# A change to a kernel

A Trainium2 kernel in raw Bass. Each change is traced through the code before it is run; then its result is given, and at the end why.

## The kernel

This version passes the check below. Parts that the changes do not touch are left out, as marked.

~~~python
from contextlib import ExitStack
import concourse.bass as bass
from concourse import mybir
F32 = mybir.dt.float32
F16 = mybir.dt.float16
ALU = mybir.AluOpType
ACT = mybir.ActivationFunctionType
AX = mybir.AxisListType
P = 128
HALF = P // 2
def sandwich(nc, x, Wk, Wq, Wv, Wo, bo, W_r, W_k, W_v, mu_r, mu_k, out):
    B, L, A = x.shape
    H, HS, M, ITERS = 16, 16, 64, 6
    KB = A // P
    HB = H // KB
    PAIRS, PB = H // 2, H // 2 // KB
    CH = 512
    NC, NT = L // CH, CH // P
    DEN = L // M
    TM = P // DEN
    EPS = 1e-5
    QSCALE = HS ** -0.5
    assert HS * HB == P and M == HALF and NC == 4 and NT == 4
    ctx = ExitStack()
    with ctx:
        def sb(name, shape, dt=F32, c=ctx):
            return c.enter_context(nc.sbuf_tensor(name, shape, dt))
        def sem(name):
            return ctx.enter_context(nc.semaphore(name))
        bank = [ctx.enter_context(nc.psum_tensor(f"bank{i}", [P, 512], F32)) for i in range(2)]
        wide = [ctx.enter_context(nc.psum_tensor(f"wide{i}", [P, 1024], F32)) for i in range(2)]
        acc = [ctx.enter_context(nc.psum_tensor(f"acc{i}", [P, 512], F32)) for i in range(2)]
        lm_dram = nc.dram_tensor("landmarks", [B, P, 4 * KB * M], F16).ap()
        zt_dram = nc.dram_tensor("inverse", [B, P, PAIRS * M], F32).ap()
# ... lines 35 to 51 left out
        wkT = sb("wkT", [P, KB, A])
# ... lines 53 to 60 left out
        NCONST = 17
        NW = 7 + 1 + 2
        part1 = ctx.enter_context(ExitStack())
        GR = 4
        ROWS = range(GR)
        NTL = NC * NT
# ... lines 67 to 80 left out
        X = [sb(f"X{s}", [P, PAIRS, M], c=part1) for s in ROWS]
        XT = [sb(f"XT{s}", [P, PAIRS, M], c=part1) for s in ROWS]
# ... lines 83 to 90 left out
        XS, ZS, SS = 64.0, 16.0, 16.0
# ... lines 92 to 116 left out
        STATS = ([("st", 0), ("st", 1)] + [k for s in range(2, GR) for k in (("pw", s - 2), ("st", s))]
# ... lines 118 to 126 left out
        def pm(t):
            return t.rearrange("p (a m) -> p a m", a=PAIRS)
        def of(steps, i, *key):
            return i * len(steps) + steps.index(key) + 1
# ... lines 131 to 133 left out
        xin = [sb(f"xin{i}", [P, NT, A], c=part2) for i in range(2)]
# ... lines 135 to 140 left out
        vv = sb("vv", [P, L // P, A], c=part2)
# ... lines 142 to 163 left out
        x2T = [sb(f"x2T{i}", [P, KB, CH + 1], c=part2) for i in range(2)]
        dx = sb("dx", [P, KB, CH], c=part2)
        xrT = sb("xrT", [P, KB, CH], c=part2)
        xkT = sb("xkT", [P, KB, CH], c=part2)
        sg = sb("sg", [P, NT, A], c=part2)
        ka = sb("ka", [P, KB, CH], c=part2)
        ob = [sb(f"ob{i}", [P, NT, A], c=part2) for i in range(2)]
        held = {e: sem(f"held_{n}") for e, n in ((nc.sync.engine, "sp"), (nc.vector.engine, "dve"), (nc.gpsimd.engine, "pool"), (nc.tensor.engine, "pe"))}
        def hold(eng):
            eng.sem_inc(held[eng.engine], 1)
        class Norm:
            def __init__(self, name, copies=1):
                self.st = sb(name + "_st", [P, NT, 6], c=part2)
                self.mv = [sb(f"{name}_mv{i}", [P, NT, 2], c=part2) for i in range(copies)]
                self.ln = sb(name + "_ln", [P, NT], c=part2)
                self.rstd = [sb(f"{name}_rstd{i}", [P, NT], c=part2) for i in range(copies)]
                self.stats_made = sem(name + "_stats")
                self.mv_made = sem(name + "_mv")
                self.ln_made = sem(name + "_ln")
                self.rstd_made = sem(name + "_rstd")
                self.applied = sem(name + "_applied")
                self.copies = copies
            def stats(self, dve, src, g, c):
                dve.wait_ge(self.mv_made, g)
                for t in range(NT):
                    ins = nc.vector.bn_stats(self.st[:, t, :], src[:, t, :])
                ins.then_inc(self.stats_made, 1)
                dve.wait_ge(self.stats_made, g + 1)
                if not (isinstance(g, int) and g < self.copies):
                    dve.wait_ge(self.applied, g + 1 - self.copies)
                hold(dve)
                for t in range(NT):
                    ins = nc.vector.bn_aggr(self.mv[c % self.copies][:, t, :], self.st[:, t, :])
                ins.then_inc(self.mv_made, 1)
            def root(self, act, g, c):
                act.wait_ge(self.rstd_made, g)
                act.wait_ge(self.mv_made, g + 1)
                nc.scalar.activation(self.ln[:, :], self.mv[c % self.copies][:, :, 1], ACT.Ln,
                                     bias=EPS).then_inc(self.ln_made, 1)
                act.wait_ge(self.ln_made, g + 1)
                nc.scalar.activation(self.rstd[c % self.copies][:, :], self.ln[:, :], ACT.Exp,
                                     scale=-0.5).then_inc(self.rstd_made, 1)
            def apply(self, dve, dst, src, g, c):
                dve.wait_ge(self.rstd_made, g + 1)
                k = c % self.copies
                for t in range(NT):
                    ins = nc.vector.tensor_scalar(dst[:, t, :], src[:, t, :], self.mv[k][:, t, 0:1],
                                                  self.rstd[k][:, t:t + 1], ALU.subtract, ALU.mult)
                ins.then_inc(self.applied, 1)
        norm_x = Norm("norm_x", 2)
# ... lines 214 to 217 left out
        x_in = [sem(f"x_in{i}") for i in range(2)]
        xhat_read = sem("xhat_read")
        bank_full = [sem(f"bank{i}_full") for i in range(2)]
        bank_drained = [sem(f"bank{i}_drained") for i in range(2)]
        wide_full = [sem(f"wide{i}_full") for i in range(2)]
        wide_drained = [sem(f"wide{i}_drained") for i in range(2)]
        acc_full = [sem(f"acc{i}_full") for i in range(2)]
        acc_drained = [sem(f"acc{i}_drained") for i in range(2)]
# ... lines 226 to 246 left out
        carry = sem("carry")
        dx_made = sem("dx_made")
        xr_made = sem("xr_made")
        xk_scaled = sem("xk_scaled")
        xk_made = sem("xk_made")
# ... lines 252 to 258 left out
        NEXT = ("X", "XA", "R", "A", "B1", "B2", "C1", "C2", "M", "F")
        PRO = [("X", 0), ("X", 1), ("XA", 0), ("R", 0), ("XA", 1), ("A", 0), ("X", 2), ("B1", 0), ("R", 1),
               ("B2", 0), ("XA", 2), ("C1", 0), ("A", 1), ("C2", 0), ("X", 3), ("B1", 1), ("R", 2), ("B2", 1),
               ("XA", 3), ("C1", 1), ("A", 2), ("C2", 1), ("B1", 2), ("R", 3), ("B2", 2), ("C1", 2), ("A", 3),
               ("C2", 2), ("B1", 3), ("B2", 3), ("C1", 3), ("C2", 3), ("M", 0),
               ("F", 0), ("F", 1), ("F", 2), ("F", 3)]
        BODY = [("W", 0), ("D", 0), ("E", 0), ("V", 0), ("X", 0), ("H", 0), ("D", 1), ("O", 0), ("XA", 0),
                ("E", 1), ("OA", 0), ("R", 0), ("X", 1), ("N", 0), ("XA", 1), ("A", 0), ("B1", 0), ("H", 1),
                ("NA", 0), ("B2", 0), ("T", 0), ("D", 2), ("O", 1), ("C1", 0), ("R", 1), ("OA", 1), ("X", 2),
                ("G1", 0), ("C2", 0), ("E", 2), ("N", 1), ("XA", 2), ("A", 1), ("B1", 1), ("H", 2), ("NA", 1),
                ("B2", 1), ("G2", 0), ("T", 1), ("D", 3), ("O", 2), ("C1", 1), ("GA", 0), ("R", 2), ("OA", 2),
                ("X", 3), ("G1", 1), ("C2", 1), ("E", 3), ("N", 2), ("XA", 3), ("A", 2), ("B1", 2), ("H", 3),
                ("NA", 2), ("B2", 2), ("G2", 1), ("T", 2), ("O", 3), ("C1", 2), ("GA", 1), ("R", 3), ("OA", 3),
                ("A", 3), ("C2", 2), ("B1", 3), ("G1", 2), ("B2", 3), ("N", 3), ("C1", 3), ("NA", 3),
                ("C2", 3), ("M", 0), ("F", 0), ("T", 3), ("G2", 2), ("F", 1), ("GA", 2), ("G1", 3), ("F", 2),
                ("G2", 3), ("GA", 3), ("F", 3)]
        LAST = [k for k in BODY if k[0] not in NEXT]
        USES = {"X": (0, 0, 0), "R": (1, 0, 0), "A": (2, 0, 1), "B1": (0, 1, 0), "B2": (0, 1, 0), "C1": (0, 1, 0), "C2": (0, 1, 0), "M": (1, 0, 0),
                "F": (0, 2, 0), "W": (1, 0, 1), "V": (1, 0, 0), "D": (1, 0, 0), "E": (0, 2, 0), "H": (1, 0, 1),
                "O": (1, 0, 0), "N": (0, 0, 0), "XA": (0, 0, 0), "OA": (0, 0, 0), "NA": (0, 0, 0), "GA": (0, 0, 0),
                "T": (1, 0, 0), "G1": (2, 0, 0), "G2": (1, 0, 0)}
        class Use:
            def __init__(self, counts):
                self.bank, self.wide, self.acc = counts
        def uses(stages, start):
            at, n = {}, list(start)
            for key in stages:
                at[key] = Use(n)
                n = [a + b for a, b in zip(n, USES[key[0]])]
            return at, n
        _, pro_n = uses(PRO, (0, 0, 0))
        _, body_n = uses(BODY, (0, 0, 0))
        def part2_program(eng, stage):
            at, _ = uses(PRO, (0, 0, 0))
            for key in PRO:
                if key[0] in stage:
                    stage[key[0]](at, 0, key[1])
            with eng.Fori(0, B - 1) as b:
                base = [p + b * n for p, n in zip(pro_n, body_n)]
                at, _ = uses(BODY, base)
                for key in BODY:
                    if key[0] in stage:
                        stage[key[0]](at, b + 1 if key[0] in NEXT else b, key[1])
            base = [p + (B - 1) * n for p, n in zip(pro_n, body_n)]
            at, _ = uses(LAST, base)
            for key in LAST:
                if key[0] in stage:
                    stage[key[0]](at, B - 1, key[1])
        def older(b, c):
            return b * NC + max(c - 1, 0)
        @block.sync
        def _(sp):
# ... lines 311 to 340 left out
            sp.wait_ge(setup2, 6)
            def load_bd(dst, lo, key, b, done):
                n = 2 if lo else 1
                src = lm_dram[bass.ds(b, 1)].rearrange("a p (t w k m) -> p (a t) w k m", t=2, w=2, k=KB)
                for h in range(HB):
                    r = slice(h * HS, (h + 1) * HS)
                    for t in range(n):
                        sp.dma_start(dst[r, t, :, h, :], src[r, t, key, :, :]).then_inc(done, 16)
            def stage_X(at, b, c):
                if c == 0:
                    if not isinstance(b, int):
                        sp.wait_ge(m3_max, b)
                        hold(sp)
                    load_bd(kA_bd, False, 1, b, kA_bd_in)
                    if isinstance(b, int):
                        load_bd(q_bd, True, 0, b, q_bd_in)
                if not (isinstance(b, int) and c < 2):
                    sp.wait_ge(norm_x.applied, b * NC + c - 1)
                    hold(sp)
                src = x[bass.ds(b, 1), c * CH:(c + 1) * CH, :].rearrange("a (t p) n -> p (a t) n", p=P)
                sp.dma_start(xin[c % 2][:, :, :], src).then_inc(x_in[c % 2], 16)
            def stage_F(at, b, c):
                if c:
                    return
                if not isinstance(b, int):
                    sp.wait_ge(k_bd_free, b)
                    sp.wait_ge(zt_free, b)
                    hold(sp)
                load_bd(kE_bd, True, 1, b, kE_bd_in)
                sp.dma_start(zt[:, :, :].rearrange("p a m -> p (a m)"),
                             zt_dram[bass.ds(b, 1)].rearrange("a p n -> p (a n)")).then_inc(zt_in, 16)
            def stage_W(at, b, c):
                if not isinstance(b, int):
                    sp.wait_ge(q_bd_free, b + 1)
                    hold(sp)
                    load_bd(q_bd, True, 0, b + 1, q_bd_in)
            def stage_E(at, b, c):
                sp.wait_ge(xm_made, older(b, c))
                hold(sp)
                src = x[bass.ds(b, 1), c * CH:(c + 1) * CH, :].rearrange("a (t p) n -> p (a t) n", p=P)
                sp.dma_start(xres[c % 2][:, :, :], src).then_inc(res_in[c % 2], 16)
            def stage_GA(at, b, c):
                sp.wait_ge(fin_made, b * NC + c + 1)
                hold(sp)
                dst = out[bass.ds(b, 1), c * CH:(c + 1) * CH, :].rearrange("a (t p) n -> p (a t) n", p=P)
                sp.dma_start(dst, ob[c % 2][:, :, :]).then_inc(fin_out[c % 2], 16)
            part2_program(sp, {"X": stage_X, "F": stage_F, "W": stage_W, "E": stage_E, "GA": stage_GA})
            for i in range(2):
                sp.wait_ge(fin_out[i], 16 * B * NC // 2)
        @block.gpsimd
        def _(pool):
            g = nc.gpsimd
            g.memset(ident[:, :], 0.0).then_inc(const_made, 1)
# ... lines 394 to 397 left out
            g.memset(neg_sel[:, :, :], 0.0).then_inc(const_made, 1)
            pool.wait_ge(const_made, 6)
            g.affine_select(out=ident[:, :], in_=ident[:, :], compare_op=ALU.not_equal, fill=1.0, base=0,
                            pattern=[[-1, P]], channel_multiplier=1).then_inc(const_made, 1)
            o = M - TM
            g.affine_select(out=pool_w[:, :], in_=pool_w[:, :], compare_op=ALU.is_ge, fill=0.0, base=DEN * o,
                            pattern=[[-DEN, 2 * M - TM]], channel_multiplier=1).then_inc(const_made, 1)
            pool.wait_ge(const_made, 8)
            g.affine_select(out=pool_w[:, :], in_=pool_w[:, :], compare_op=ALU.is_ge, fill=0.0,
                            base=DEN - 1 - DEN * o, pattern=[[DEN, 2 * M - TM]],
                            channel_multiplier=-1).then_inc(const_made, 1)
            g.affine_select(out=head_mask[:, :], in_=head_mask[:, :], compare_op=ALU.is_ge, fill=0.0, base=0,
                            pattern=[[-HS, HB]], channel_multiplier=1).then_inc(const_made, 1)
            pool.wait_ge(const_made, 10)
            g.affine_select(out=head_mask[:, :], in_=head_mask[:, :], compare_op=ALU.is_ge, fill=0.0,
                            base=HS - 1, pattern=[[HS, HB]], channel_multiplier=-1).then_inc(const_made, 1)
# ... lines 414 to 424 left out
            g.memset(ones4[0:PB, :], 1.0).then_inc(const_made, 1)
            pool.wait_ge(const_made, 7)
            g.tensor_tensor(eye[:, :], ident[:, 0:M], ident[:, M:P], ALU.add).then_inc(const_made, 1)
            for s in ROWS:
                for t in (XT_bd, ST_bd, ZT_bd):
                    g.memset(t[s][:, :, :, :], 0.0).then_inc(p_zero, 1)
            pool.wait_ge(p_pe, len(pe_steps) * B // GR)
            pool.wait_ge(p_dve, len(dve_steps) * B // GR)
            pool.wait_ge(lm_out, 16 * B)
            pool.wait_ge(zt_out, 16 * B)
            g.memset(q_bd[:, :, :, :, :], 0.0).then_inc(setup2, 1)
            g.memset(kA_bd[:, :, :, :, :], 0.0).then_inc(setup2, 1)
# ... lines 437 to 439 left out
            g.memset(m1T[:, :], 0.0).then_inc(setup2, 1)
            def stage_OA(at, b, c):
                n = b * NC + c
                pool.wait_ge(res_in[c % 2], 16 * (b * 2 + c // 2 + 1))
                pool.wait_ge(norm_y.applied, n + 1)
                pool.wait_ge(fin_made, b * NC + max(c - 2, 0))
                g.tensor_tensor(xm[c % 3][:, :, :], yy[:, :, :], xres[c % 2][:, :, :],
                                ALU.add).then_inc(xm_made, 1)
            def stage_GA(at, b, c):
                pool.wait_ge(norm_f.applied, b * NC + c + 1)
                g.tensor_tensor(ob[c % 2][:, :, :], ob[c % 2][:, :, :], xm[c % 3][:, :, :],
                                ALU.add).then_inc(fin_made, 1)
            part2_program(pool, {"OA": stage_OA, "GA": stage_GA})
        @block.scalar
        def _(act):
            sc = nc.scalar
            nc.scalar.preload_act_table_set("natural_log_exp_and_others")
            for w, dst in enumerate([wrT, wkT, wvT]):
                act.wait_ge(wT_full, w + 1)
                sc.activation(dst[:, :, :], wide[w % 2][:, 0:KB * A].rearrange("p (k n) -> p k n", k=KB),
                              ACT.Copy).then_inc(wT_drained, 1)
            act.wait_ge(p_zero, 3 * GR)
            with act.Fori(0, B // GR) as i:
# ... lines 463 to 467 left out
                for s in ROWS:
                    act.wait_ge(p_pe, of(pe_steps, i, "lT", s))
                    sc.activation(xlT[s][:, :, :], pb[s][1][:, 0:KB * M].rearrange("p (k m) -> p k m", k=KB),
                                  ACT.Copy).then_inc(p_act, 1)
                for s in ROWS:
                    act.wait_ge(p_pe, of(pe_steps, i, "qk", s))
                    qk = pb[s][0][:, 0:2 * KB * M].rearrange("p (a k m) -> p a k m", a=2, k=KB)
                    sc.activation(qlT[s][:, 0, :, :], qk[:, 0, :, :], ACT.Copy, scale=QSCALE).then_inc(p_act, 1)
                    sc.activation(qlT[s][:, 1, :, :], qk[:, 1, :, :], ACT.Copy).then_inc(p_act, 1)
                    act.wait_ge(p_act, of(act_steps, i, "kl", s))
# ... lines 478 to 491 left out
                def high(name, it, s, dst, src, scale):
                    act.wait_ge(p_pe, of(pe_steps, i, name, it, s))
                    sc.activation(dst[s][:, :, 0, :], pm(src), ACT.Copy, scale=scale).then_inc(p_act, 1)
# ... lines 495 to 518 left out
            act.wait_ge(zt_out, 16 * B)
            def stage_X(at, b, c):
                if not (isinstance(b, int) and c < 2):
                    act.wait_ge(norm_x.applied, b * NC + c - 1)
                norm_x.root(act, b * NC + c, c)
            def stage_R(at, b, c):
                u, a = at["R", c].bank, at["R", c].acc
                for k in range(KB):
                    act.wait_ge(bank_full[k], u + 1)
                    sc.activation(xT[:, k, :], bank[k][:, :], ACT.Copy).then_inc(bank_drained[k], 1)
            def stage_A(at, b, c):
                u, a = at["A", c].bank, at["A", c].acc
                span = slice(c * CH, (c + 1) * CH)
                for k in range(KB):
                    act.wait_ge(bank_full[k], u + 1)
                    sc.activation(qh[:, k, span], bank[k][:, :], ACT.Copy, scale=QSCALE).then_inc(q_hi, 1)
                for k in range(KB):
                    act.wait_ge(acc_full[k], a + 1)
                    sc.activation(kh[:, k, span], acc[k][:, :], ACT.Copy).then_inc(k_hi, 1)
            def stage_F(at, b, c):
                u = at["F", 0].wide
                for t in range(c * NT, (c + 1) * NT):
                    act.wait_ge(wide_full[t % 2], u + t // 2 + 1)
                    if t >= 2:
                        act.wait_ge(e3_read, b * (NC * NT - 1) + t - 1)
                    sc.activation(e3[t % 2][:, :], wide[t % 2][:, :], ACT.Exp).then_inc(wide_drained[t % 2], 1)
            def stage_W(at, b, c):
                a = at["W", 0].acc
                act.wait_ge(acc_full[0], a + 1)
                sc.activation(uT[:, :], acc[0][:, 0:KB * P], ACT.Copy).then_inc(acc_drained[0], 1)
                act.wait_ge(acc_full[1], a + 1)
                sc.activation(rs3[:, :], acc[1][:, 0:256], ACT.Copy).then_inc(acc_drained[1], 1)
            def stage_V(at, b, c):
                u = at["V", 0].bank
                for j in range(2):
                    r = slice(j * HALF, (j + 1) * HALF)
                    act.wait_ge(bank_full[j], u + 1)
                    act.wait_ge(setup2, 6)
                    sc.activation(wbd[r, :, j, :], bank[j][r, 0:PAIRS * HS].rearrange("p (a d) -> p a d", a=PAIRS),
                                  ACT.Copy).then_inc(bank_drained[j], 1)
            def stage_D(at, b, c):
                u = at["D", c]
                for j in range(2):
                    act.wait_ge(bank_full[j], u.bank + 1)
                    sc.activation(m1T[0:H, j * 256:(j + 1) * 256], bank[j][0:H, 0:256],
                                  ACT.Copy).then_inc(bank_drained[j], 1)
            def stage_E(at, b, c):
                u = at["E", c]
                for j in range(PAIRS // 2):
                    act.wait_ge(wide_full[j % 2], u.wide + j // 2 + 1)
                    sc.activation(p1[:, 2 * j:2 * j + 2, :], wide[j % 2][:, :].rearrange("p (a n) -> p a n", a=2),
                                  ACT.Exp).then_inc(wide_drained[j % 2], 1)
            def stage_H(at, b, c):
                u, n = at["H", c].bank, b * NC + c
                for k in range(KB):
                    act.wait_ge(bank_full[k], u + 1)
                    act.wait_ge(acc_drained[k], at["H", c].acc)
                    sc.activation(rc[:, k, :], bank[k][:, :], ACT.Ln).then_inc(bank_drained[k], 1)
                    act.wait_ge(bank_drained[k], u + 1)
                    sc.activation(rc[:, k, :], rc[:, k, :], ACT.Exp, scale=-1.0).then_inc(rc_made, 1)
            def stage_O(at, b, c):
                u, n = at["O", c].bank, b * NC + c
                norm_y.root(act, n, c)
            def stage_N(at, b, c):
                norm_m.root(act, b * NC + c, c)
            def stage_T(at, b, c):
                u, n = at["T", c].bank, b * NC + c
                act.wait_ge(carry, n)
                act.wait_ge(xk_made, older(b, c))
                for k in range(KB):
                    act.wait_ge(bank_full[k], u + 1)
                    sc.activation(x2T[c % 2][:, k, 1:CH + 1], bank[k][:, :], ACT.Copy).then_inc(bank_drained[k], 1)
            def stage_G1(at, b, c):
                u, n = at["G1", c].bank, b * NC + c
                act.wait_ge(norm_f.stats_made, n)
                for j in range(2):
                    act.wait_ge(bank_full[j], u + 1)
                    sc.activation(sg[:, 2 * j:2 * j + 2, :], bank[j][:, :].rearrange("p (t n) -> p t n", t=2),
                                  ACT.Exp, scale=-1.0).then_inc(bank_drained[j], 1)
                for k in range(KB):
                    act.wait_ge(bank_full[k], u + 2)
                    sc.activation(ka[:, k, :], bank[k][:, :], ACT.Relu).then_inc(bank_drained[k], 1)
                for k in range(KB):
                    act.wait_ge(bank_drained[k], u + 2)
                ins = sc.activation(ka[:, :, :], ka[:, :, :], ACT.Square)
                ins.then_inc(ka_made, 1)
                for j in range(2):
                    act.wait_ge(bank_drained[j], u + 1)
                sc.activation(sg[:, :, :], sg[:, :, :], ACT.Ln, bias=1.0).then_inc(sg_ln, 1)
                act.wait_ge(sg_ln, n + 1)
                sc.activation(sg[:, :, :], sg[:, :, :], ACT.Exp, scale=-1.0).then_inc(sg_made, 1)
            def stage_G2(at, b, c):
                n = b * NC + c
                act.wait_ge(norm_f.applied, n)
                norm_f.root(act, n, c)
            part2_program(act, {"X": stage_X, "R": stage_R, "A": stage_A, "V": stage_V, "D": stage_D, "F": stage_F, "W": stage_W, "E": stage_E, "H": stage_H, "O": stage_O, "N": stage_N, "T": stage_T, "G1": stage_G1,
                                "G2": stage_G2})
        @block.vector
        def _(dve):
# ... lines 618 to 629 left out
                def done(*k):
                    dve.wait_ge(p_dve, of(dve_steps, i, *k))
# ... lines 632 to 683 left out
                def low(hi_key, dst, src, scale):
                    dve.wait_ge(p_act, of(act_steps, i, *hi_key))
                    v.scalar_tensor_tensor(out=dst[:, :, 1, :], in0=src, scalar=scale, in1=dst[:, :, 0, :],
                                           op0=ALU.mult, op1=ALU.subtract).then_inc(p_dve, 1)
                def blocks(lo_key, dst, src):
                    done(*lo_key)
                    for j in range(2):
                        r = slice(j * HALF, (j + 1) * HALF)
                        ins = v.tensor_copy(dst[r, :, :, j * M:(j + 1) * M], src[r, :, :, :])
                    ins.then_inc(p_dve, 1)
# ... lines 694 to 739 left out
            dve.wait_ge(zt_out, 16 * B)
            def stage_X(at, b, c):
                dve.wait_ge(x_in[c % 2], 16 * (b * 2 + c // 2 + 1))
                norm_x.stats(dve, xin[c % 2], b * NC + c, c)
            def stage_XA(at, b, c):
                if not (isinstance(b, int) and c < 2):
                    dve.wait_ge(xhat_read, b * NC + c - 1)
                norm_x.apply(dve, xhat[c % 2], xin[c % 2], b * NC + c, c)
            def stage_A(at, b, c):
                u, n = at["A", c], b * NC + c
                span = slice(c * CH, (c + 1) * CH)
                for k in range(KB):
                    dve.wait_ge(q_hi, n * KB + k + 1)
                    v.scalar_tensor_tensor(out=ql[:, k, span], in0=bank[k][:, :], scalar=QSCALE, in1=qh[:, k, span],
                                           op0=ALU.mult, op1=ALU.subtract).then_inc(bank_drained[k], 1)
                for k in range(KB):
                    dve.wait_ge(k_hi, n * KB + k + 1)
                    v.tensor_tensor(kl[:, k, span], acc[k][:, :], kh[:, k, span],
                                    ALU.subtract).then_inc(acc_drained[k], 1)
                for j in range(2):
                    dve.wait_ge(bank_full[j], u.bank + 2)
                    v.tensor_copy(vv[:, c * NT + 2 * j:c * NT + 2 * j + 2, :],
                                  bank[j][:, :].rearrange("p (t n) -> p t n", t=2)).then_inc(bank_drained[j], 1)
            def row_maxima(at, b, c, half):
                u = at[f"B{half + 1}", c]
                for j in (2 * half, 2 * half + 1):
                    dve.wait_ge(wide_full[j % 2], u.wide + 1)
                    v.tensor_reduce(m3[:, 2 * j:2 * j + 2, c], wide[j % 2][:, :].rearrange("p (a n) -> p a n", a=2),
                                    AX.X, ALU.max).then_inc(wide_drained[j % 2], 1)
            def token_maxima(at, b, c, half):
                u = at[f"C{half + 1}", c]
                for t in (2 * half, 2 * half + 1):
                    dve.wait_ge(wide_full[t % 2], u.wide + 1)
                    v.tensor_reduce(m1[:, c * NT + t, :], wide[t % 2][:, :].rearrange("p (h m) -> p h m", h=H),
                                    AX.X, ALU.max).then_inc(wide_drained[t % 2], 1)
            def stage_M(at, b, c):
                u = at["M", 0]
                dve.wait_ge(wide_drained[1], u.wide)
                v.tensor_reduce(m3m[:, :], m3[:, :, :], AX.X, ALU.max).then_inc(m3_max, 1)
                for k in range(KB):
                    dve.wait_ge(bank_full[k], u.bank + 1)
                    v.scalar_tensor_tensor(out=nmax[0:PB, k, :, :],
                                           in0=bank[k][0:PB, 0:P].unsqueeze(1).to_broadcast([PB, PB, P]), scalar=-1.0,
                                           in1=ident[0:PB, 0:PB].unsqueeze(2).to_broadcast([PB, PB, P]),
                                           op0=ALU.mult, op1=ALU.mult).then_inc(bank_drained[k], 1)
            def stage_W(at, b, c):
                u = at["W", 0].bank
                dve.wait_ge(bank_full[1], u + 1)
                v.reciprocal(rr3[:, :], bank[1][:, 0:PAIRS]).then_inc(bank_drained[1], 1)
                dve.wait_ge(bank_full[0], u + 1)
                dve.wait_ge(bank_drained[1], u + 1)
                for j in range(2):
                    r = slice(j * HALF, (j + 1) * HALF)
                    ins = v.tensor_tensor(un[r, :, :],
                                          bank[0][r, 0:KB * P].rearrange("p (a h d) -> p a h d", h=2, d=HS)[:, :, j, :],
                                          rr3[r, :].unsqueeze(2).to_broadcast([HALF, PAIRS, HS]), ALU.mult)
                ins.then_inc(bank_drained[0], 1)
            def stage_H(at, b, c):
                a, n = at["H", c].acc, b * NC + c
                for k in range(KB):
                    dve.wait_ge(acc_full[k], a + 1)
                    dve.wait_ge(rc_made, n * KB + k + 1)
                    v.tensor_tensor(oT[:, k, :], acc[k][:, :], rc[:, k, :], ALU.mult).then_inc(acc_drained[k], 1)
            def stage_O(at, b, c):
                u, n = at["O", c].bank, b * NC + c
                dve.wait_ge(xm_made, n)
                for j in range(2):
                    dve.wait_ge(bank_full[j], u + 1)
                    v.tensor_tensor(yy[:, 2 * j:2 * j + 2, :], bank[j][:, :].rearrange("p (t n) -> p t n", t=2),
                                    bo_all[:, :].unsqueeze(1).to_broadcast([P, 2, A]),
                                    ALU.add).then_inc(bank_drained[j], 1)
                for j in range(2):
                    dve.wait_ge(bank_drained[j], u + 1)
                norm_y.stats(dve, yy, n, c)
            def stage_OA(at, b, c):
                norm_y.apply(dve, yy, yy, b * NC + c, c)
            def stage_N(at, b, c):
                n = b * NC + c
                dve.wait_ge(xm_made, n + 1)
                norm_m.stats(dve, xm[c % 3], n, c)
            def stage_NA(at, b, c):
                dve.wait_ge(x2h_read, b * NC + c)
                norm_m.apply(dve, x2h, xm[c % 3], b * NC + c, c)
            def stage_T(at, b, c):
                u, n = at["T", c].bank, b * NC + c
                dve.wait_ge(xk_made, n)
                if c == 0:
                    v.memset(x2T[0][:, :, 0:1], 0.0).then_inc(carry, 1)
                else:
                    v.tensor_copy(x2T[c % 2][:, :, 0:1], x2T[(c + 1) % 2][:, :, CH:CH + 1]).then_inc(carry, 1)
                dve.wait_ge(carry, n + 1)
                for k in range(KB):
                    dve.wait_ge(bank_drained[k], u + 1)
                cur, prev = x2T[c % 2][:, :, 1:CH + 1], x2T[c % 2][:, :, 0:CH]
                v.tensor_tensor(dx[:, :, :], cur, prev, ALU.subtract).then_inc(dx_made, 1)
                dve.wait_ge(dx_made, n + 1)
                for w, dst, made in ((0, xrT, xr_made), (1, xkT, xk_made)):
                    for k in range(KB):
                        ins = v.scalar_tensor_tensor(out=dst[:, k, :], in0=dx[:, k, :], scalar=mu[:, w, k:k + 1],
                                                     in1=x2T[c % 2][:, k, 0:CH], op0=ALU.mult, op1=ALU.add)
                    ins.then_inc(made, 1)
            def stage_G2(at, b, c):
                u, n = at["G2", c].bank, b * NC + c
                dve.wait_ge(sg_made, n + 1)
                dve.wait_ge(fin_out[c % 2], 16 * (b * 2 + c // 2))
                for j in range(2):
                    dve.wait_ge(bank_full[j], u + 1)
                    v.tensor_tensor(ob[c % 2][:, 2 * j:2 * j + 2, :], bank[j][:, :].rearrange("p (t n) -> p t n", t=2),
                                    sg[:, 2 * j:2 * j + 2, :], ALU.mult).then_inc(bank_drained[j], 1)
                for j in range(2):
                    dve.wait_ge(bank_drained[j], u + 1)
                norm_f.stats(dve, ob[c % 2], n, c)
            def stage_GA(at, b, c):
                norm_f.apply(dve, ob[c % 2], ob[c % 2], b * NC + c, c)
            part2_program(dve, {"X": stage_X, "XA": stage_XA, "OA": stage_OA, "NA": stage_NA, "GA": stage_GA, "A": stage_A, "B1": lambda at, b, c: row_maxima(at, b, c, 0),
# ... lines 855 to 859 left out
        def _(pe):
# ... lines 861 to 873 left out
            def heads(dst, left, right, sem_value=None):
                for a in range(PAIRS):
                    for j in range(2):
                        r = slice(j * HALF, (j + 1) * HALF)
                        ins = mm(dst[r, a * M:(a + 1) * M], left[r, a, :], right(r, a), start=True, stop=True)
                return ins
            pe.wait_ge(eyes_made, 4)
            def product(dst, left, right, added=()):
                for a in range(PAIRS):
                    terms = [(l(a), r) for l, r in added]
                    terms += [(left[:, a, 0, :], right[:, a, 0, :]), (left[:, a, 0, :], right[:, a, 1, :]),
                              (left[:, a, 1, :], right[:, a, 0, :])]
                    for n, (l, r) in enumerate(terms):
                        ins = mm(dst[:, a * M:(a + 1) * M], l, r, start=(n == 0), stop=(n == len(terms) - 1))
                return ins
# ... lines 889 to 953 left out
            def stage_R(at, b, c):
                u, n = at["R", c], b * NC + c
                pe.wait_ge(norm_x.applied, n + 1)
                for k in range(KB):
                    pe.wait_ge(bank_drained[k], u.bank)
                    for t in range(NT):
                        ins = tr(bank[k][:, t * P:(t + 1) * P], xhat[c % 2][:, t, k * P:(k + 1) * P], ident[:, :])
                    ins.then_inc(bank_full[k], 1)
# ... lines 962 to 983 left out
            def row_maxima(at, b, c, half):
                u, a0 = at[f"B{half + 1}", c], at["A", c]
                span = slice(c * CH, (c + 1) * CH)
                for k in range(KB):
                    pe.wait_ge(acc_drained[k], a0.acc + 1)
                if c == 0:
                    pe.wait_ge(q_bd_in, 16 * 2 * HB * (b + 1))
                for j in (2 * half, 2 * half + 1):
                    pe.wait_ge(wide_drained[j % 2], u.wide)
                    for a in range(2):
                        k, q = (2 * j + a) // PB, (2 * j + a) % PB
                        ins = mm(wide[j % 2][:, a * CH:(a + 1) * CH],
                                 q_bd[:, 0, k, 2 * q:2 * q + 2, :].rearrange("p h m -> p (h m)"), kh[:, k, span],
                                 start=True, stop=True)
                    ins.then_inc(wide_full[j % 2], 1)
# ... lines 999 to 1011 left out
            def stage_M(at, b, c):
                u = at["M", 0]
                for j in range(2):
                    pe.wait_ge(bank_drained[j], u.bank)
                    pe.wait_ge(wide_drained[j], u.wide)
                    pe.wait_ge(acc_drained[j], u.acc)
                pe.wait_ge(m3_max, b + 1)
                for k in range(KB):
                    tr(bank[k][0:PB, 0:P], m3m[:, k * PB:(k + 1) * PB], ident[:, :]).then_inc(bank_full[k], 1)
            def stage_F(at, b, c):
                u = at["F", 0]
                NTL = NC * NT
                def sums(t):
                    pe.wait_ge(wide_drained[t % 2], u.wide + t // 2 + 1)
                    if t == 0:
                        for j in range(2):
                            pe.wait_ge(acc_drained[j], at["F", 0].acc)
                    first, last = t == 0, t == NTL - 1
                    for q in range(4):
                        ins = mm(acc[1][32 * q:32 * q + 32, 0:256], ones32[:, :], e3[t % 2][:, q * 256:(q + 1) * 256],
                                 start=first, stop=last, skip_group_check=True)
                    if last:
                        ins.then_inc(acc_full[1], 1)
                    for a in range(PAIRS):
                        k, q = a // PB, a % PB
                        ins = mm(acc[0][32 * q:32 * q + 32, k * P:(k + 1) * P], vv[:, t, 32 * a:32 * a + 32],
                                 e3[t % 2][:, a * P:(a + 1) * P], start=(first and k == 0), stop=last,
                                 skip_group_check=True)
                    ins.then_inc(acc_full[0] if last else e3_read, 1)
                if c == 0:
                    for k in range(KB):
                        pe.wait_ge(bank_drained[k], at["M", 0].bank + 1)
                for t in range(c * NT, (c + 1) * NT):
                    pe.wait_ge(wide_drained[t % 2], u.wide + t // 2)
                    tok = slice(t * P, (t + 1) * P)
                    for k in range(KB):
                        dst = wide[t % 2][:, k * 512:(k + 1) * 512]
                        qb = [q_bd[:, e, k, :, :].rearrange("p h m -> p (h m)") for e in range(2)]
                        mm(dst, ones4[:, :], nmax[:, k, :, :].rearrange("p a n -> p (a n)"), start=True, stop=False)
                        mm(dst, kh[:, k, tok], qb[0], start=False, stop=False)
                        mm(dst, kh[:, k, tok], qb[1], start=False, stop=False)
                        ins = mm(dst, kl[:, k, tok], qb[0], start=False, stop=True)
                    ins.then_inc(wide_full[t % 2], 1)
                    if t:
                        sums(t - 1)
                if c == NC - 1:
                    sums(NTL - 1)
            def stage_W(at, b, c):
                u, a0 = at["W", 0].bank, at["W", 0].acc
                pe.wait_ge(acc_drained[0], a0 + 1)
                pe.wait_ge(bank_drained[0], u)
                for k in range(KB):
                    ins = tr(bank[0][:, k * P:(k + 1) * P], uT[:, k * P:(k + 1) * P], ident[:, :])
                    if k == 0:
                        ins.then_inc(q_bd_free, 1)
                ins.then_inc(bank_full[0], 1)
                pe.wait_ge(acc_drained[1], a0 + 1)
                pe.wait_ge(bank_drained[1], u)
                for h in range(2):
                    ins = mm(bank[1][:, 0:PAIRS].rearrange("p (q h) -> p h q", h=2)[:, h, :],
                             rs3[:, h * P:(h + 1) * P], ident[:, 0:P:32], start=True, stop=True)
                ins.then_inc(bank_full[1], 1)
            def stage_V(at, b, c):
                u, w = at["V", 0].bank, at["W", 0].bank + 1
                pe.wait_ge(zt_in, 16 * (b + 1))
                pe.wait_ge(bank_drained[0], w)
                for j in range(2):
                    pe.wait_ge(bank_drained[j], u)
                hold(pe)
                for j in range(2):
                    r = slice(j * HALF, (j + 1) * HALF)
                    for a in range(PAIRS):
                        ins = mm(bank[j][r, a * HS:(a + 1) * HS], zt[r, a, :], un[r, a, :], start=True, stop=True)
                    ins.then_inc(bank_full[j], 1)
            def stage_D(at, b, c):
                u = at["D", c]
                for j in range(2):
                    pe.wait_ge(bank_drained[j], u.bank)
                    for t in range(2):
                        ins = tr(bank[j][0:H, t * P:(t + 1) * P], m1[:, c * NT + 2 * j + t, :], ident[:, :])
                    ins.then_inc(bank_full[j], 1)
# ... lines 1093 to 1134 left out
            def stage_O(at, b, c):
                u, h = at["O", c].bank, at["H", c].acc
                for k in range(KB):
                    pe.wait_ge(acc_drained[k], h + 1)
                for j in range(2):
                    pe.wait_ge(bank_drained[j], u)
                    for t in range(2):
                        dst = bank[j][:, t * A:(t + 1) * A]
                        tok = slice((2 * j + t) * P, (2 * j + t + 1) * P)
                        for k in range(KB):
                            ins = mm(dst, oT[:, k, tok], wo[:, k, :], start=(k == 0), stop=(k == KB - 1))
                    ins.then_inc(bank_full[j], 1)
            def stage_T(at, b, c):
                u, n = at["T", c].bank, b * NC + c
                pe.wait_ge(norm_m.applied, n + 1)
                for k in range(KB):
                    pe.wait_ge(bank_drained[k], u)
                    for t in range(NT):
                        ins = tr(bank[k][:, t * P:(t + 1) * P], x2h[:, t, k * P:(k + 1) * P], ident[:, :])
                    ins.then_inc(bank_full[k], 1)
            def stage_G1(at, b, c):
                u, n = at["G1", c].bank, b * NC + c
                pe.wait_ge(xr_made, n + 1)
                for j in range(2):
                    pe.wait_ge(bank_drained[j], u)
                    for t in range(2):
                        tok = slice((2 * j + t) * P, (2 * j + t + 1) * P)
                        for k in range(KB):
                            ins = mm(bank[j][:, t * A:(t + 1) * A], xrT[:, k, tok], wrT[:, k, :], start=(k == 0),
                                     stop=(k == KB - 1))
                            if j == 0 and t == 0 and k == 0:
                                ins.then_inc(x2h_read, 1)
                    ins.then_inc(bank_full[j], 1)
                pe.wait_ge(xk_made, n + 1)
                for o in range(KB):
                    pe.wait_ge(bank_drained[o], u + 1)
                    for k in range(KB):
                        ins = mm(bank[o][:, :], wkT[:, k, o * P:(o + 1) * P], xkT[:, k, :], start=(k == 0),
                                 stop=(k == KB - 1))
                    ins.then_inc(bank_full[o], 1)
            def stage_G2(at, b, c):
                u, n = at["G2", c].bank, b * NC + c
                pe.wait_ge(ka_made, n + 1)
                for j in range(2):
                    pe.wait_ge(bank_drained[j], u)
                    for t in range(2):
                        tok = slice((2 * j + t) * P, (2 * j + t + 1) * P)
                        for k in range(KB):
                            ins = mm(bank[j][:, t * A:(t + 1) * A], ka[:, k, tok], wvT[:, k, :], start=(k == 0),
                                     stop=(k == KB - 1))
                    ins.then_inc(bank_full[j], 1)
            part2_program(pe, {"R": stage_R, "A": stage_A, "B1": lambda at, b, c: row_maxima(at, b, c, 0),
                                "B2": lambda at, b, c: row_maxima(at, b, c, 1),
# ... lines 1188 to 1191 left out
_INS = ["L0_attn_x", "L0_attn_Wk", "L0_attn_Wq", "L0_attn_Wv", "L0_attn_Wo", "L0_attn_bo", "L0_ffn_W_r",
        "L0_ffn_W_k", "L0_ffn_W_v", "L0_ffn_mu_r", "L0_ffn_mu_k"]
def kernel(**inputs):
# ... lines 1195 to 1199 left out
    for name in _INS:
        a = np.ascontiguousarray(inputs[name])
        arrays[f"in_{name}"] = a
        args.append(nc.dram_tensor(f"in_{name}", a.shape, mybir.dt.from_np(a.dtype), kind="ExternalInput").ap())
    shape = inputs["L0_attn_x"].shape
    args.append(nc.dram_tensor("out", shape, F32, kind="ExternalOutput").ap())
# ... lines 1206 to 1208 left out
~~~

## The check

Each version is built for the chip and then run in the instruction-level simulator with its race detector on. The run must end, and the outputs must be finite and agree with the reference within bounds. A version can fail by a data race, a semaphore race, a deadlock, NaN or inf, wrong values, a read of memory that it has not written, or a refusal by the build. The simulator fills memory that was never written with NaN and refuses most reads of bytes that still belong to an earlier tile.

## Change 1, to the kernel above

~~~diff
--- before.py
+++ after.py
@@ -263,12 +263,12 @@
                ("C2", 2), ("B1", 3), ("B2", 3), ("C1", 3), ("C2", 3), ("M", 0),
                ("F", 0), ("F", 1), ("F", 2), ("F", 3)]
         BODY = [("W", 0), ("D", 0), ("E", 0), ("V", 0), ("X", 0), ("H", 0), ("D", 1), ("O", 0), ("XA", 0),
-                ("E", 1), ("OA", 0), ("R", 0), ("X", 1), ("N", 0), ("XA", 1), ("A", 0), ("B1", 0), ("H", 1),
-                ("NA", 0), ("B2", 0), ("T", 0), ("D", 2), ("O", 1), ("C1", 0), ("R", 1), ("OA", 1), ("X", 2),
-                ("G1", 0), ("C2", 0), ("E", 2), ("N", 1), ("XA", 2), ("A", 1), ("B1", 1), ("H", 2), ("NA", 1),
-                ("B2", 1), ("G2", 0), ("T", 1), ("D", 3), ("O", 2), ("C1", 1), ("GA", 0), ("R", 2), ("OA", 2),
-                ("X", 3), ("G1", 1), ("C2", 1), ("E", 3), ("N", 2), ("XA", 3), ("A", 2), ("B1", 2), ("H", 3),
-                ("NA", 2), ("B2", 2), ("G2", 1), ("T", 2), ("O", 3), ("C1", 2), ("GA", 1), ("R", 3), ("OA", 3),
+                ("E", 1), ("OA", 0), ("R", 0), ("N", 0), ("X", 1), ("A", 0), ("XA", 1), ("B1", 0), ("H", 1),
+                ("NA", 0), ("B2", 0), ("T", 0), ("D", 2), ("O", 1), ("C1", 0), ("R", 1), ("OA", 1), ("G1", 0),
+                ("C2", 0), ("X", 2), ("E", 2), ("N", 1), ("XA", 2), ("A", 1), ("B1", 1), ("H", 2), ("NA", 1),
+                ("B2", 1), ("G2", 0), ("T", 1), ("D", 3), ("O", 2), ("C1", 1), ("R", 2), ("OA", 2), ("GA", 0),
+                ("G1", 1), ("C2", 1), ("X", 3), ("E", 3), ("N", 2), ("XA", 3), ("A", 2), ("B1", 2), ("H", 3),
+                ("NA", 2), ("B2", 2), ("G2", 1), ("T", 2), ("O", 3), ("C1", 2), ("R", 3), ("OA", 3), ("GA", 1),
                 ("A", 3), ("C2", 2), ("B1", 3), ("G1", 2), ("B2", 3), ("N", 3), ("C1", 3), ("NA", 3),
                 ("C2", 3), ("M", 0), ("F", 0), ("T", 3), ("G2", 2), ("F", 1), ("GA", 2), ("G1", 3), ("F", 2),
                 ("G2", 3), ("GA", 3), ("F", 3)]
@@ -276,7 +276,7 @@
         USES = {"X": (0, 0, 0), "R": (1, 0, 0), "A": (2, 0, 1), "B1": (0, 1, 0), "B2": (0, 1, 0), "C1": (0, 1, 0), "C2": (0, 1, 0), "M": (1, 0, 0),
                 "F": (0, 2, 0), "W": (1, 0, 1), "V": (1, 0, 0), "D": (1, 0, 0), "E": (0, 2, 0), "H": (1, 0, 1),
                 "O": (1, 0, 0), "N": (0, 0, 0), "XA": (0, 0, 0), "OA": (0, 0, 0), "NA": (0, 0, 0), "GA": (0, 0, 0),
-                "T": (1, 0, 0), "G1": (2, 0, 0), "G2": (1, 0, 0)}
+                "T": (1, 0, 0), "G1": (1, 0, 1), "G2": (1, 0, 0)}
         class Use:
             def __init__(self, counts):
                 self.bank, self.wide, self.acc = counts
@@ -346,6 +346,12 @@
                     r = slice(h * HS, (h + 1) * HS)
                     for t in range(n):
                         sp.dma_start(dst[r, t, :, h, :], src[r, t, key, :, :]).then_inc(done, 16)
+            def load_x(b, c):
+                if not (isinstance(b, int) and c < 2):
+                    sp.wait_ge(norm_x.applied, b * NC + c - 1)
+                    hold(sp)
+                src = x[bass.ds(b, 1), c * CH:(c + 1) * CH, :].rearrange("a (t p) n -> p (a t) n", p=P)
+                sp.dma_start(xin[c % 2][:, :, :], src).then_inc(x_in[c % 2], 16)
             def stage_X(at, b, c):
                 if c == 0:
                     if not isinstance(b, int):
@@ -354,11 +360,11 @@
                     load_bd(kA_bd, False, 1, b, kA_bd_in)
                     if isinstance(b, int):
                         load_bd(q_bd, True, 0, b, q_bd_in)
-                if not (isinstance(b, int) and c < 2):
-                    sp.wait_ge(norm_x.applied, b * NC + c - 1)
-                    hold(sp)
-                src = x[bass.ds(b, 1), c * CH:(c + 1) * CH, :].rearrange("a (t p) n -> p (a t) n", p=P)
-                sp.dma_start(xin[c % 2][:, :, :], src).then_inc(x_in[c % 2], 16)
+                if isinstance(b, int):
+                    load_x(b, c)
+            def stage_XA(at, b, c):
+                if not isinstance(b, int) and c < 2:
+                    load_x(b, c + 2)
             def stage_F(at, b, c):
                 if c:
                     return
@@ -371,6 +377,8 @@
                              zt_dram[bass.ds(b, 1)].rearrange("a p n -> p (a n)")).then_inc(zt_in, 16)
             def stage_W(at, b, c):
                 if not isinstance(b, int):
+                    load_x(b + 1, 0)
+                    load_x(b + 1, 1)
                     sp.wait_ge(q_bd_free, b + 1)
                     hold(sp)
                     load_bd(q_bd, True, 0, b + 1, q_bd_in)
@@ -384,7 +392,7 @@
                 hold(sp)
                 dst = out[bass.ds(b, 1), c * CH:(c + 1) * CH, :].rearrange("a (t p) n -> p (a t) n", p=P)
                 sp.dma_start(dst, ob[c % 2][:, :, :]).then_inc(fin_out[c % 2], 16)
-            part2_program(sp, {"X": stage_X, "F": stage_F, "W": stage_W, "E": stage_E, "GA": stage_GA})
+            part2_program(sp, {"X": stage_X, "XA": stage_XA, "F": stage_F, "W": stage_W, "E": stage_E, "GA": stage_GA})
             for i in range(2):
                 sp.wait_ge(fin_out[i], 16 * B * NC // 2)
         @block.gpsimd
@@ -445,11 +453,19 @@
                 pool.wait_ge(fin_made, b * NC + max(c - 2, 0))
                 g.tensor_tensor(xm[c % 3][:, :, :], yy[:, :, :], xres[c % 2][:, :, :],
                                 ALU.add).then_inc(xm_made, 1)
+            def stage_T(at, b, c):
+                u, n = at["T", c].bank, b * NC + c
+                pool.wait_ge(xk_made, n)
+                pool.wait_ge(carry, n + 1)
+                for k in range(KB):
+                    pool.wait_ge(bank_drained[k], u + 1)
+                g.tensor_tensor(dx[:, :, :], x2T[c % 2][:, :, 1:CH + 1], x2T[c % 2][:, :, 0:CH],
+                                ALU.subtract).then_inc(dx_made, 1)
             def stage_GA(at, b, c):
                 pool.wait_ge(norm_f.applied, b * NC + c + 1)
                 g.tensor_tensor(ob[c % 2][:, :, :], ob[c % 2][:, :, :], xm[c % 3][:, :, :],
                                 ALU.add).then_inc(fin_made, 1)
-            part2_program(pool, {"OA": stage_OA, "GA": stage_GA})
+            part2_program(pool, {"OA": stage_OA, "T": stage_T, "GA": stage_GA})
         @block.scalar
         def _(act):
             sc = nc.scalar
@@ -535,6 +551,11 @@
                 for k in range(KB):
                     act.wait_ge(acc_full[k], a + 1)
                     sc.activation(kh[:, k, span], acc[k][:, :], ACT.Copy).then_inc(k_hi, 1)
+                for j in range(2):
+                    act.wait_ge(bank_full[j], u + 2)
+                    sc.activation(vv[:, c * NT + 2 * j:c * NT + 2 * j + 2, :],
+                                  bank[j][:, :].rearrange("p (t n) -> p t n", t=2), ACT.Copy)\
+                        .then_inc(bank_drained[j], 1)
             def stage_F(at, b, c):
                 u = at["F", 0].wide
                 for t in range(c * NT, (c + 1) * NT):
@@ -595,11 +616,12 @@
                     act.wait_ge(bank_full[j], u + 1)
                     sc.activation(sg[:, 2 * j:2 * j + 2, :], bank[j][:, :].rearrange("p (t n) -> p t n", t=2),
                                   ACT.Exp, scale=-1.0).then_inc(bank_drained[j], 1)
-                for k in range(KB):
-                    act.wait_ge(bank_full[k], u + 2)
-                    sc.activation(ka[:, k, :], bank[k][:, :], ACT.Relu).then_inc(bank_drained[k], 1)
-                for k in range(KB):
-                    act.wait_ge(bank_drained[k], u + 2)
+                a = at["G1", c].acc
+                for k in range(KB):
+                    act.wait_ge(acc_full[k], a + 1)
+                    sc.activation(ka[:, k, :], acc[k][:, :], ACT.Relu).then_inc(acc_drained[k], 1)
+                for k in range(KB):
+                    act.wait_ge(acc_drained[k], a + 1)
                 ins = sc.activation(ka[:, :, :], ka[:, :, :], ACT.Square)
                 ins.then_inc(ka_made, 1)
                 for j in range(2):
@@ -756,10 +778,6 @@
                     dve.wait_ge(k_hi, n * KB + k + 1)
                     v.tensor_tensor(kl[:, k, span], acc[k][:, :], kh[:, k, span],
                                     ALU.subtract).then_inc(acc_drained[k], 1)
-                for j in range(2):
-                    dve.wait_ge(bank_full[j], u.bank + 2)
-                    v.tensor_copy(vv[:, c * NT + 2 * j:c * NT + 2 * j + 2, :],
-                                  bank[j][:, :].rearrange("p (t n) -> p t n", t=2)).then_inc(bank_drained[j], 1)
             def row_maxima(at, b, c, half):
                 u = at[f"B{half + 1}", c]
                 for j in (2 * half, 2 * half + 1):
@@ -827,11 +845,6 @@
                     v.memset(x2T[0][:, :, 0:1], 0.0).then_inc(carry, 1)
                 else:
                     v.tensor_copy(x2T[c % 2][:, :, 0:1], x2T[(c + 1) % 2][:, :, CH:CH + 1]).then_inc(carry, 1)
-                dve.wait_ge(carry, n + 1)
-                for k in range(KB):
-                    dve.wait_ge(bank_drained[k], u + 1)
-                cur, prev = x2T[c % 2][:, :, 1:CH + 1], x2T[c % 2][:, :, 0:CH]
-                v.tensor_tensor(dx[:, :, :], cur, prev, ALU.subtract).then_inc(dx_made, 1)
                 dve.wait_ge(dx_made, n + 1)
                 for w, dst, made in ((0, xrT, xr_made), (1, xkT, xk_made)):
                     for k in range(KB):
@@ -1167,11 +1180,11 @@
                     ins.then_inc(bank_full[j], 1)
                 pe.wait_ge(xk_made, n + 1)
                 for o in range(KB):
-                    pe.wait_ge(bank_drained[o], u + 1)
+                    pe.wait_ge(acc_drained[o], at["G1", c].acc)
                     for k in range(KB):
-                        ins = mm(bank[o][:, :], wkT[:, k, o * P:(o + 1) * P], xkT[:, k, :], start=(k == 0),
+                        ins = mm(acc[o][:, :], wkT[:, k, o * P:(o + 1) * P], xkT[:, k, :], start=(k == 0),
                                  stop=(k == KB - 1))
-                    ins.then_inc(bank_full[o], 1)
+                    ins.then_inc(acc_full[o], 1)
             def stage_G2(at, b, c):
                 u, n = at["G2", c].bank, b * NC + c
                 pe.wait_ge(ka_made, n + 1)
~~~

### Trace

**Step 1. Hunks in order.**
- BODY: X1, XA1, X2, X3, GA0 and GA1 move; the last rows, from `("A", 3)` on, stay as they were.
- USES: G1 goes from (2,0,0) to (1,0,1).
- SP: new `load_x`. Loads into `xin` move to XA for chunks 2 and 3, and to W for chunks 0 and 1 of the next batch. Semaphores are `x_in`, `norm_x.applied` and held.
- Pool: new stage_T computes `dx`, reading `x2T` and waiting on `xk_made`, `carry` and `bank_drained`.
- ACT stage_A: takes over the `vv` evacuation from `bank[j]`. ACT G1: Relu reads `acc[k]` and increments `acc_drained`.
- DVE: loses the `vv` copies and the `dx` subtract with its waits.
- PE G1: the key product goes to `acc[o]`, with `acc_drained` and `acc_full`.

**Step 2. Can a moved x load overwrite an xin still in use?** W at b=0 calls `load_x(1, 0)`: `norm_x.applied >= 3`, then `load_x(1, 1)`: `>= 4`. The value 3 means chunks 0 to 2 of batch 0 are applied, so xin[0] (last holding chunk 2) is free; 4 frees xin[1]. At XA c=0, b=1, chunk 2 waits for 5, which is chunk 0 of batch 1 applied. XA c=1 waits for 6. The x_in[0] totals are 16, 32 (prologue), 48, 64, matching `16 * (b * 2 + c // 2 + 1)`. No two loads on one x_in are in flight together. At the last trip b+1 = B-1, within bounds; LAST passes an int and loads nothing. This closes on the wait in `load_x`.

**Step 3. Does the SP queue block itself?** XA0 on SP waits for DVE's XA0, and E1 follows it. DVE before XA0 needs chunk 0's x (loaded at W) and `xm_made` from earlier chunks, fed by the previous batch. XA1 stands after E1 on SP; DVE before its XA1 has OA0, N0, X1 and A0, needing residual chunk 0 and x chunk 1, both already issued. X2 on DVE needs only the XA0 load. No cycle appears in the printed lines.

**Step 4. dx on Pool.** Pool waits `xk_made` n, so DVE has finished reading the previous dx and the increment covers both readers in queue order of the last instruction; it waits `carry` n+1 for column 0 and `bank_drained[k]` u+1 for ACT's columns. DVE then waits `dx_made` n+1, which carries those orders over to its reads of `x2T` and to the next carry copy. ACT's overwrite of the buffer two chunks on waits `xk_made`, later than Pool's read. Operands are SBUF only, legal for GpSimd. Pool order OA0, T0, OA1, T1, OA2, GA0, ..., OA3, GA1: OA3 waits `fin_made` b*4+1, given by GA0 before it. The chain moves forward.

**Step 5. vv on ACT.** ACT waits `bank_full[j]` u+2, then writes vv and increments `bank_drained[j]`, keeping A's two bank uses. PE's M stage waits `bank_drained` up to `u.bank`, which includes A3's vv increments, so F reads finished vv. The older batch's vv readers end with the `acc_full` increments that ACT awaits in W, before its next A0. PE's stage_A is left out; the count of two is unchanged.

**Step 6. Who else owns acc when G1 writes it?** G1 waits `pe.wait_ge(acc_drained[o], at["G1", c].acc)`. For G1 0, 1 and 2 the preceding acc users in BODY are H and A, each counted once and each draining. Those chunks look sound. PE's stage_H is left out.

The end of BODY reads `("M", 0), ("F", 0), ("T", 3), ("G2", 2), ("F", 1), ("GA", 2), ("G1", 3), ("F", 2), ("G2", 3), ("GA", 3), ("F", 3)`. F has USES (0,2,0), yet its `sums` accumulate into `acc[0]` and `acc[1]` from t=0, with `start` only at the first tile, until t=15, where `acc_full` is raised for W. Question: is an F accumulation open when G1 3 runs?

F0 issues sums 0 to 2, F1 issues sums 3 to 6. Then G1 3 runs on PE. Its wait value is the drains up to G1 2 (F contributes none), already reached: F's own wait at t=0 asked for `at["F", 0].acc`, which equals `at["G1", 3].acc`, as T, G2, GA and F add zero. So the wait passes at once and `mm(acc[o][:, :], wkT..., start=(k == 0))` writes all 128 partitions and 512 columns of both banks. F's partial sums lie in columns 0 to 255 of acc[1] and the first 256 of acc[0]; they are overwritten. The Trainium skill's PSUM page says a `first_mm` matmul clears the bank's bits and overwrites its outputs. Tiles 0 to 6 are lost.

**Step 7. What orders F2 after ACT's Relu read?** ACT at G1 3 reads `acc[k][:, :]` after `acc_full[k]` and then increments `acc_drained[k]`. PE's next stage after G1 3 is F2 (GA has no PE stage). F2 at t=8 waits `wide_drained[0] >= u.wide + 4`, which is the Exp of t=6, and then fills wide[0]. It calls `sums(7)`, which waits `wide_drained[1] >= u.wide + 4`, the Exp of t=7. Both Exps belong to ACT's F1, ahead of G1 3 on that queue. The `acc_drained` wait sits under `if t == 0` only, so it is skipped for t=7. Then PE writes acc[1] and acc[0] with `start=False`.

Nothing makes PE wait for Relu. PE has issued the key product and continues to F2, while ACT at that point still has the Exp gates and Relus. ACT reads acc[0] and acc[1] whole; PE writes columns 0 to 255 of the same banks and partitions. That is an unordered read and write of the same bytes, and also the bank collision the PSUM page describes between TensorE writes and ScalarE reads.

**Step 8. Does this region run, and on every schedule?** The prologue has F but no G1. The loop `Fori(0, B - 1)` runs the BODY, with B a multiple of GR = 4 by `B // GR`, so at least three trips when the kernel does any work. The first trip reaches G1 3 between F1 and F2. The missing wait does not depend on data. The counts still agree: G1 3 raises `acc_full` to its value, F's last sums raise the next, W awaits it. So no deadlock is implied; execution goes through to the conflict.

**Step 9. Weighing.** The x loads, dx and vv moves hold. G1 3 inside F's open accumulation gives two faults: destroyed partial sums, which would end as wrong values, and PE's sums(7) writing acc while ACT's Relu may be reading it, with no semaphore between. The overwrite is met as a fault only at the output comparison; the unordered access is met during the run, in the first loop trip. A check on the open group is possible but F's products carry `skip_group_check=True`. The forecast is a data race on the acc banks, with wrong values as the second candidate.

Verdict before the run: it fails with a data race (chance of passing: 4 in 100).

### Result

The version failed with a data race.

~~~text
PsumBankConflict: PSUM bank conflict (core 0): PE WRITE(acc0) and the earlier Activation READ(acc0) both use PSUM bank 6, partitions 0-31, and nothing orders them: the earlier instruction is Activation instruction #597 and engine PE is only synchronized with Activation instructions through #594.
Prior Instruction I-2060 : ACT Activation wait:S[acc0_full]>=R[Activation_tmp_2057] out=[dt.float32@ka_set:[[1024, 128], [1, 512]]] in=[dt.float32@acc0_set:[[512, 128], [1, 512]], 0, 1, 0] func=ActivationFunctionType.Relu  update:S[acc0_drained]++1
Current Instruction I-10860 :  PE Matmult out=[dt.float32@acc0_set:[[512, 32], [1, 128]]] in=[dt.float32@e31_set:[[1024, 128], [1, 128]], dt.float32@vv_set+1792:[[4096, 128], [1, 32]]] start_tensor_calc=False stop_tensor_calc=False tile_size=(128, 32) tile_position=(0, 0) 
~~~

## Trying a fix

Steps 6 and 7 found this. Prior I-2060, Activation #597, is the chunk 3 Relu of `acc0`; I-10860 reads `e31` and `vv+1792` (7 * 256), hence `sums(7)`. PE knows Activation only through #594. `("G1", 3)` must release acc before `("F", 0)`.

~~~diff
--- before.py
+++ after.py
@@ -271,5 +271,5 @@
                 ("NA", 2), ("B2", 2), ("G2", 1), ("T", 2), ("O", 3), ("C1", 2), ("R", 3), ("OA", 3), ("GA", 1),
                 ("A", 3), ("C2", 2), ("B1", 3), ("G1", 2), ("B2", 3), ("N", 3), ("C1", 3), ("NA", 3),
-                ("C2", 3), ("M", 0), ("F", 0), ("T", 3), ("G2", 2), ("F", 1), ("GA", 2), ("G1", 3), ("F", 2),
+                ("C2", 3), ("T", 3), ("G2", 2), ("G1", 3), ("M", 0), ("F", 0), ("F", 1), ("GA", 2), ("F", 2),
                 ("G2", 3), ("GA", 3), ("F", 3)]
         LAST = [k for k in BODY if k[0] not in NEXT]
~~~

With G1 3 ahead of M, `at["F", 0].acc` counts its use, so M and F's first tile wait for both Relus, and no acc user is left between F0 and W. T3 still follows NA3, and G1 3 still follows T3 and G2 2, so the waits point backward. Bank counts follow the list. The main risk is a hidden second race in the moved `vv`, `dx` or x loads, or in a left-out stage; passing is likelier. Chance of passing: 85 in 100.

The patched version passed the check.

The pass confirms that ending G1 3's use of `acc` before `("F", 0)` removes the reported conflict and that the outputs agree; the patched version was not run on a chip. It cures the fault: M and F's first tile wait for that use. It gives up the interleaving of T 3, G2 2 and G1 3 with M, F0 and F1.

## Why change 1 failed

The deciding rule is that no TensorE write may run beside a ScalarE read in one bank and quadrant; the message and the Trainium skill's PSUM page give it, and the page reports PSUM_COLLISION and wrong reads. Before the change, the same interleaving was safe because G1 used only `bank`. The changed version was not run on a chip; there the two accesses could collide, and the overwritten sums would give wrong values even without overlap.

The trace in hindsight. The forecast was right. Step 7 decided it: the missing `acc_drained` wait for t = 7 is the reported pair. Step 6's second fault, the overwritten sums, follows from the code, but the run stopped before the output comparison that would show it; the patched version lacks it, since G1 3 has finished with `acc` before F opens its sums. Step 8's "B a multiple of GR = 4" does not follow from `B // GR` alone, since floor division proves no multiple and B is not printed; the failure itself shows that the region ran. Steps 5 and 6 touch left-out PE stages and say so. The result does not test the closures of steps 2 to 5 on their own; the patch leaves their waits in place, moves T 3 earlier in BODY, and passes.

To carry over. When a product moves to another PSUM bank, list every stage that holds that bank, including one whose use count is zero because the use is counted at a later stage (F's at W), and check whether the moved stage is scheduled inside that span and what the holding stage's later writes wait for.
